# A change to a kernel

A Trainium2 kernel in Tile for eight cores. Each change is traced through the code before it is run; then its result is given, and at the end why.

## The inputs

From the reference program:

~~~python
kernel_name = 'mk_conv_seq_d2_conv_nchw256_e588f0'
~~~

The reference program's inputs, by name, type and shape, before any split over the cores:

~~~text
x: bfloat16 [8, 256, 128, 128]
L0_conv_pw1_w: bfloat16 [256, 256]
L0_conv_pw1_b: bfloat16 [256]
L0_conv_fc1_w: bfloat16 [512, 256]
L0_conv_fc1_b: bfloat16 [512]
L0_conv_fc2_w: bfloat16 [256, 512]
L0_conv_fc2_b: bfloat16 [256]
L0_conv_off_w: bfloat16 [6, 256]
L0_conv_off_b: bfloat16 [6]
L0_conv_dw3: bfloat16 [256, 1, 3, 3]
L0_conv_dw5: bfloat16 [256, 1, 5, 5]
L0_conv_dw7: bfloat16 [256, 1, 7, 7]
L0_conv_pw_w: bfloat16 [256, 768]
L0_conv_pw_b: bfloat16 [256]
L1_conv_w_in: bfloat16 [16, 256]
L1_conv_w_out: bfloat16 [256, 16]
~~~

## The kernel

This version passes the check below.

~~~python
import contextlib
import numpy as np
import concourse.bass as bass
from concourse import mybir
from concourse.libnrt import PhysicalAddress, get_dma_mask_from_physical, logical_to_physical_core_id
BF = mybir.dt.bfloat16
F32 = mybir.dt.float32
ACT = mybir.ActivationFunctionType
OP = mybir.AluOpType
AX = mybir.AxisListType
PI = float(np.pi)
BW = float(np.radians(15.0))
FAR = np.float32(np.float64(np.float32(PI)) - np.float64(np.float32(BW)))
if np.float64(FAR) < np.float64(np.float32(PI)) - np.float64(np.float32(BW)):
    FAR = np.nextafter(FAR, np.float32(4))
FAR = float(FAR)
NB = 5
RH = 70
WP = 136
def input_shard_spec():
    return {"x": (("core_a", "core_b"), None, None, None)}
def _consts():
    k = np.arange(128)
    sg = np.where(k < 64, k, k - 128).astype(np.float64)
    ky, kx = np.meshgrid(sg, sg, indexing="ij")
    theta = (np.arctan2(ky, kx) + np.pi).astype(np.float32)
    high = np.sqrt(ky * ky + kx * kx) > 0.3 * 64
    deg = np.degrees(np.arctan2(ky, kx) + np.pi) % 180.0
    bins = np.clip(np.ceil(deg - 1e-7).astype(int) - 1, 0, 179)
    oh = np.zeros((128, 128, 182), np.float32)
    i, j = np.indices((128, 128))
    wgt = high.astype(np.float32) / 16.0
    oh[i, j, bins] += 0.25 * wgt
    oh[i, j, bins + 1] += 0.5 * wgt
    oh[i, j, bins + 2] += 0.25 * wgt
    oh = oh[:, :, 1:181].transpose(1, 0, 2)
    half = oh[:, :65].copy()
    mir = (-k) % 128
    half[:, 1:64] += oh[mir][:, mir[1:64]]
    ph = 2 * np.pi * np.outer(k, k) / 128.0
    s = 1.0 / np.sqrt(128.0)
    c, sn = np.cos(ph) * s, np.sin(ph) * s
    A, B = slice(0, 65), slice(1, 64)
    dft = np.concatenate([
        c, -sn, c, sn], 1)
    d2 = np.concatenate([
        c[:, A], -sn[:, B], sn[:, A], c[:, B],
        sn[:, A], c[:, B], -c[:, A], sn[:, B]], 1)
    dft2 = np.stack([d2, np.concatenate([d2[64:], d2[:64]], 0)], 0)
    wt = np.full(65, 2.0)
    wt[[0, 64]] = 1.0
    cs = 0.8 * np.concatenate([wt[:, None] * c[A, :64], -2.0 * sn[B, :64]], 0)
    kyr = np.concatenate([np.arange(65), np.arange(1, 64)])
    th2 = np.stack([theta[A].T, theta[mir][:, mir][A].T], 1)
    hi2 = high[A].T
    geo = np.concatenate([th2.reshape(128, 130), np.where(hi2, 1.0, 1.25), hi2 * 0.25], 1).astype(np.float32)
    per = np.zeros((8, 128, 3), np.float32)
    for r in range(8):
        p = r % 2
        per[r, :, 0] = p
        per[r, :, 1] = 1 - p
        per[r, :, 2] = np.where((kyr * p) % 2, -1.0, 1.0)
    sbig = np.zeros((128, 153), np.float32)
    valid = np.zeros((128, 3), np.float32)
    for g in range(4):
        for d in range(7):
            sbig[32 * g + d, 32 * g + d + 25] = 1.0
        valid[32 * g:32 * g + 7, 0] = 1
        valid[32 * g + 1:32 * g + 6, 1] = 1
        valid[32 * g + 2:32 * g + 5, 2] = 1
    sel = np.zeros((128, 100), np.float32)
    for ch in range(128):
        g, kk, jj = ch // 32, (ch % 32) // 8, ch % 8
        for i3 in range(3):
            sel[ch, i3 * 32 + 8 * g + jj] = 1.0
        sel[ch, 96 + kk] = 1.0
    tri = (np.arange(256)[None, :] < np.arange(128)[:, None]).astype(np.float32)
    return dict(oh=half, dft=dft, dft2=dft2, cs=cs, geo=geo, per=per, sbig=sbig, valid=valid, sel=sel, tri=tri,
                ident=np.eye(128, dtype=np.float32))
ALL = [0, 1, 2, 3, 4, 5, 6, 7]
BANKS = {"A0": [0, 1, 4, 5, 6, 7], "A1": [0, 1], "S": [2, 3], "B": [0, 1], "C": ALL, "P": ALL, "E": [4, 5, 6, 7],
         "O0": ALL, "O1": ALL}
SL0 = [0, 7, 12]
NT = [7, 5, 3]
D0 = [0, 1, 2]
def kernel(tc, ins, outs):
    nc = tc.nc
    out = outs[0]
    C = _consts()
    bf = mybir.dt.np(BF) if hasattr(mybir.dt, "np") else None
    import ml_dtypes
    bfn = ml_dtypes.bfloat16
    groups = [list(range(8))]
    x = ins["x"]
    def const(name, arr, dt):
        return nc.inline_tensor(np.ascontiguousarray(arr.astype(bfn if dt == BF else np.float32)), name="c_" + name)
    spans, at = [], 0
    for k in range(65):
        used = np.nonzero(C["oh"][:, k].any(0))[0]
        lo, hi = (0, 180) if k < 4 else (int(used[0]) // 2 * 2, (int(used[-1]) + 2) // 2 * 2)
        spans.append((lo, hi, at))
        at += hi - lo
    c_oh = const("oh", np.concatenate([C["oh"][:, k, lo:hi] for k, (lo, hi, _) in enumerate(spans)], 1), BF)
    c_dft = const("dft", C["dft"], BF)
    c_dft2 = const("dft2", C["dft2"], BF)
    c_cs = const("cs", C["cs"], BF)
    c_geo = const("geo", C["geo"], F32)
    c_per = const("per", C["per"], F32)
    c_sbig = const("sbig", C["sbig"], BF)
    c_valid = const("valid", C["valid"], F32)
    c_sel = const("sel", C["sel"], F32)
    c_tri = const("tri", C["tri"], F32)
    c_idb = const("idb", C["ident"], BF)
    c_idf = const("idf", C["ident"], F32)
    pid_s = nc.sync.partition_id()
    pid_g = nc.gpsimd.partition_id()
    with tc.sbuf_pool(name="cst", bufs=1) as cst, tc.sbuf_pool(name="sml", bufs=1) as sml, \
            tc.psum_pool(name="ps", bufs=1) as psp, tc.sbuf_pool(name="big", bufs=1) as big:
        turn = {}
        def ps(kind, dt=F32):
            banks = BANKS[kind]
            n = turn.get(kind, 0)
            turn[kind] = n + 1
            return psp.tile([128, 512 if dt == F32 else 1024], dt, name="ps" + kind, offset=2048 * banks[n % len(banks)])
        def ps2():
            n = turn.get("pair", 0)
            turn["pair"] = n + 1
            return psp.tile([128, 1024], F32, name="pair", offset=4096 * (n % 4))
        lq = [nc.scalar]
        def ld(name, src, shape, dt):
            t = cst.tile(shape, dt, name="k_" + name)
            lq[0].dma_start(out=t[:], in_=src)
            return t
        def col(name, src, n):
            tb = cst.tile([128, n], BF, name="b_" + name)
            with nc.allow_non_contiguous_dma(reason="bias column"):
                lq[0].dma_start(out=tb[:], in_=src[:].rearrange("(a p) -> p a", p=128))
            t = cst.tile([128, n], F32, name="f_" + name)
            nc.vector.tensor_copy(t[:], tb[:])
            return t
        woff = [0]
        def wtile(shape, dt, name):
            t = big.tile(shape, dt, name=name, offset=woff[0])
            woff[0] += (int(np.prod(shape[1:])) * 2 + 31) // 32 * 32
            assert woff[0] <= O_SEL
            return t
        def nat(name, src, shape):
            t = wtile(shape, BF, name="w_" + name)
            lq[0].dma_start(out=t[:], in_=src)
            return t
        idb = ld("idb", c_idb[:, :], [128, 128], BF)
        pw1n = nat("pw1", ins["L0_conv_pw1_w"][:, :].rearrange("(a p) c -> p a c", p=128), [128, 2, 256])
        L = dict(x=x, big=big, pid_s=pid_s, xs={})
        load_x(nc, 0, L)
        pw1b = col("pw1b", ins["L0_conv_pw1_b"], 2)
        npw1b = cst.tile([128, 2], F32, name="npw1b")
        nc.vector.tensor_scalar(npw1b[:], pw1b[:], -1.0, None, OP.mult)
        hb = cst.tile([128, 2], F32, name="hb")
        per = cst.tile([128, 3], F32, name="k_per")
        nc.sync.dma_start(out=per[:], in_=c_per[bass.ds(pid_s, 1), :, :].rearrange("o p f -> (o p) f"))
        nc.vector.tensor_scalar(hb[:], per[:, 0:2], pw1b[:, 0:1], None, OP.mult)
        pw1T = cst.tile([128, 2, 256], BF, name="pw1T")
        def tp(src, m, dsts):
            p = ps("P", BF)
            k = src.shape[0]
            nc.tensor.transpose(p[0:m, 0:k], src, idb[0:k, 0:k])
            for d in dsts:
                nc.any.tensor_copy(d, p[0:m, 0:k])
        for oh in range(2):
            for cc in range(2):
                tp(pw1n[:, oh, cc * 128:cc * 128 + 128], 128,
                   [pw1T[:, cc, oh * 128:oh * 128 + 128]])
        L.update(locals())
        lq[0] = nc.sync
        idf = ld("idf", c_idf[:, :], [128, 128], F32)
        sbig = ld("sbig", c_sbig[:, :], [128, 153], BF)
        valid = ld("valid", c_valid[:, :], [128, 3], F32)
        selc = ld("sel", c_sel[:, :], [128, 100], F32)
        tri = ld("tri", c_tri[:, :], [128, 256], F32)
        geo = ld("geo", c_geo[:, :], [128, 260], F32)
        dft = ld("dft", c_dft[:, :], [128, 512], BF)
        dft2 = cst.tile([128, 512], BF, name="k_dft2")
        nc.sync.dma_start(out=dft2[:], in_=c_dft2[bass.ds(pid_s % 2, 1), :, :].rearrange("o p f -> (o p) f"))
        cs0 = ld("cs", c_cs[:, :], [128, 64], BF)
        cs = cst.tile([128, 64], BF, name="k_cs2")
        nc.vector.tensor_scalar(cs[:], cs0[:], per[:, 2:3], None, OP.mult)
        ones1 = cst.tile([1, 128], F32, name="ones1")
        nc.vector.memset(ones1[:], 1.0)
        pick = cst.tile([128, 128], F32, name="pick")
        nc.gpsimd.memset(pick[:], 0.0)
        for q in range(4):
            nc.gpsimd.memset(pick[32 * q:32 * q + 2, :], 1.0)
        assert O_HIST + 2 * at <= O_X, at
        O = big.tile([128, at], BF, name="O", offset=O_HIST)
        fc1b = col("fc1b", ins["L0_conv_fc1_b"], 4)
        pwb = col("pwb", ins["L0_conv_pw_b"], 2)
        def row(name, src, n):
            tb = cst.tile([1, n], BF, name="b_" + name)
            lq[0].dma_start(out=tb[:], in_=src[:].rearrange("(o a) -> o a", o=1))
            t = cst.tile([1, n], F32, name="f_" + name)
            nc.vector.tensor_copy(t[:], tb[:])
            return t
        fc2b = cst.tile([1, 256], BF, name="b_fc2b")
        nc.sync.dma_start(out=fc2b[:], in_=ins["L0_conv_fc2_b"][:].rearrange("(o a) -> o a", o=1))
        zero = cst.tile([128, 64], BF, name="zero")
        nc.gpsimd.memset(zero[:], 0.0)
        ones1b = cst.tile([1, 128], BF, name="ones1b")
        nc.vector.memset(ones1b[:], 1.0)
        offb = row("offb", ins["L0_conv_off_b"], 6)
        fc1T = cst.tile([128, 2, 512], BF, name="fc1T")
        fc2T = cst.tile([128, 4, 256], BF, name="fc2T")
        offT = cst.tile([128, 2, 6], F32, name="offT")
        PT = cst.tile([96, 4, 256], BF, name="PT")
        winT = cst.tile([128, 2, 16], BF, name="winT")
        woT = cst.tile([128, 2, 128], BF, name="woT")
        bwk = cst.tile([128, 15, 32], BF, name="bwk")
        fc1n = nat("fc1", ins["L0_conv_fc1_w"][:, :].rearrange("(a p) c -> p a c", p=128), [128, 4, 256])
        fc2n = nat("fc2", ins["L0_conv_fc2_w"][:, :].rearrange("(a p) c -> p a c", p=128), [128, 2, 512])
        offn = nat("off", ins["L0_conv_off_w"][:, :], [6, 256])
        pwn = nat("pw", ins["L0_conv_pw_w"][:, 0:384].rearrange("(a p) c -> p a c", p=128), [128, 2, 384])
        winn = nat("win", ins["L1_conv_w_in"][:, :], [16, 256])
        won = wtile([128, 2, 4, 32], BF, name="won")
        nc.vector.memset(won[:], 0.0)
        wor = nat("wo", ins["L1_conv_w_out"][:, :].rearrange("(a p) c -> p a c", p=128), [128, 2, 16])
        for q in range(4):
            nc.vector.tensor_copy(won[:, :, q, 0:16], wor[:])
        dwz = wtile([128, 15, 4, 32], BF, name="dwz")
        nc.gpsimd.memset(dwz[:], 0.0)
        for i, nm in enumerate(["dw7", "dw5", "dw3"]):
            n = NT[i]
            t = nat(nm, ins["L0_conv_" + nm][0:128, 0, :, :], [128, n, n])
            nc.vector.tensor_copy(dwz[:, SL0[i]:SL0[i] + n, :, D0[i]:D0[i] + n],
                                  t[:].unsqueeze(2).to_broadcast([128, n, 4, n]))
        L.update(locals())
        st0 = phase_a(nc, tc, 0, L)
        for ot in range(4):
            for cc in range(2):
                tp(fc1n[:, ot, cc * 128:cc * 128 + 128], 128, [fc1T[:, cc, ot * 128:ot * 128 + 128]])
        for oh in range(2):
            for kt in range(4):
                tp(fc2n[:, oh, kt * 128:kt * 128 + 128], 128, [fc2T[:, kt, oh * 128:oh * 128 + 128]])
        for cc in range(2):
            tp(offn[:, cc * 128:cc * 128 + 128], 128, [offT[:, cc, :]])
            tp(winn[:, cc * 128:cc * 128 + 128], 128, [winT[:, cc, :]])
            tp(won[:, cc, :, :].rearrange("p a b -> p (a b)"), 128, [woT[:, cc, :]])
        nc.sync.dma_start(out=O[:], in_=c_oh[:, :])
        pwr = wtile([128, 2, 4, 3, 4, 8], BF, name="pwr")
        for oh in range(2):
            for i in range(3):
                nc.vector.tensor_copy(
                    pwr[:, oh, :, i, :, :].rearrange("p k g j -> p g k j"),
                    pwn[:, oh, (2 - i) * 128:(3 - i) * 128].rearrange("p (g k j) -> p g k j", g=4, k=4))
            for k in range(4):
                tp(pwr[:, oh, k].rearrange("p i g j -> p (i g j)"), 96, [PT[:, k, oh * 128:oh * 128 + 128]])
        for s0, s1 in ((0, 8), (8, 15)):
            p = ps("P", BF)
            for sl in range(s0, s1):
                nc.tensor.transpose(p[:, (sl - s0) * 128:(sl - s0) * 128 + 128],
                                    dwz[:, sl].rearrange("p g d -> p (g d)"), idb[:])
            pv = p[:, 0:(s1 - s0) * 128].rearrange("p (s c) -> p s c", c=128)
            for g in range(4):
                nc.any.tensor_copy(bwk[32 * g:32 * g + 32, s0:s1, :], pv[32 * g:32 * g + 32, :, 32 * g:32 * g + 32])
        L.update(locals())
        for rnd in range(2):
            if rnd == 0:
                flip_x(nc, tc, st0, None, (slice(0, 18),))
                wkt = phase_b(nc, tc, 0, L, st0)
                flip_x(nc, tc, st0, L["mean_done"], (slice(18, 36),))
                gated = start_gate(nc, tc, L)
            xr = phase_c(nc, tc, rnd, L, wkt, gated)
            xe = phase_e(nc, tc, rnd, L, xr)
            if rnd == 0:
                L["xr_first"] = xr
                st1 = phase_a(nc, tc, 1, L)
                wkt = phase_b(nc, tc, 1, L, st1)
            last = out_stage(nc, tc, rnd, L, xr, xe)
            if rnd == 0:
                gated = start_gate(nc, tc, L)
                flip_x(nc, tc, st1, last)
            (send_by_dram if rnd == 0 else send_by_sbuf)(nc, tc, rnd, L, xr)
O_SEL = 28928
O_TMP = 48512
O_HIST = 55296
O_X = 73184
O_Y0 = 96224
O_Y1 = 116704
O_T = 137184
O_S = 158688
YAT = [[0, 17408, 34816, O_X], [0, O_Y0, 17408, O_X]]
XAT = [[(O_S, O_S + 8192), (O_Y0, O_Y0 + 8192)], [(O_T, O_T + 10752), (O_Y1, O_Y1 + 8192)]]
YSAT = [[O_Y0, O_Y1], [O_Y1, 34816]]
POOL = mybir.EngineType.Pool
def unpack(L, names):
    return [L[n] for n in names.split()]
def phys(arm, logical):
    return logical_to_physical_core_id(logical, arm.node_id_4, trn_type="TRN2")
def pair_swap(nc, tc, groups, dst, src):
    with tc.collective(replica_groups=groups, shared_outs=[dst], sems=1, alternate_barrier_sems=True) as cc:
        for arm in tc.SwitchCoreId([POOL]):
            tgt = phys(arm, arm.logical ^ 1)
            pa = PhysicalAddress.from_phys(tgt, node_id=arm.node_id_4)
            cc.remote_dma(dst, src, remote_sem=cc.sems[0], pid=pa.pnc, routing_id=pa.rid,
                          dma_engine_mask=get_dma_mask_from_physical(arm.pa.phys, tgt))
        cc.wait_inc(cc.sems[0], 16, acquire=[dst])
def load_x(nc, rnd, L):
    if rnd in L["xs"]:
        return L["xs"][rnd]
    x, big, pid_s = unpack(L, "x big pid_s")
    xs = big.tile([128, 2, RH, 128], BF, name="xs", offset=O_Y1)
    half = pid_s % 2
    for cc in range(2):
        cr = slice(cc * 128, cc * 128 + 128)
        nc.sync.dma_start(out=xs[:, cc, 0:3, :], in_=x[rnd, cr, 61:64, :])
        nc.sync.dma_start(out=xs[:, cc, 67:70, :], in_=x[rnd, cr, 64:67, :])
    for q in range(4):
        for cc in range(2):
            cr = slice(cc * 128, cc * 128 + 128)
            nc.sync.dma_start(out=xs[:, cc, 3 + 16 * q:19 + 16 * q, :],
                              in_=x[rnd, cr, bass.ds(half * 64 + 16 * q, 16), :])
    L["xs"][rnd] = xs
    return xs
def phase_a(nc, tc, rnd, L):
    ps, sml, big, per, hb, idb, pw1T, pw1b, npw1b, groups = unpack(
        L, "ps sml big per hb idb pw1T pw1b npw1b groups")
    xs = load_x(nc, rnd, L)
    self_ = big.tile([128, 36, WP], F32, name="sel", offset=O_SEL)
    sel = self_[:].bitcast(BF).rearrange("p h (w t) -> p h t w", t=2)
    X = big.tile([128, NB, 32, 36], F32, name="X", offset=O_X)
    nc.gpsimd.memset(self_[:, :, 0:3], 0.0)
    nc.gpsimd.memset(self_[:, :, 131:136], 0.0)
    nc.gpsimd.memset(self_[:, 0], 0.0)
    nc.gpsimd.memset(self_[:, 35], 0.0)
    st = sml.tile([128, 48], F32, name="st")
    own = sml.tile([128, 4], F32, name="own")
    oth = sml.tile([128, 4], F32, name="oth")
    junk = sml.tile([128, 2, 512], BF, name="junk")
    sx = [ps("S") for _ in range(1 + rnd)]
    def halo(r0, fl):
        p = ps("A%d" % rnd)
        for cc in range(2):
            nc.tensor.matmul(p[:, 0:384], lhsT=pw1T[:, cc, 0:128],
                             rhs=xs[:, cc, r0:r0 + 3, :].rearrange("p a b -> p (a b)"), start=cc == 0, stop=cc == 1)
        pv = p[:, 0:384].rearrange("p (a b) -> p a b", a=3)
        for a in range(3):
            r = r0 + a + 1
            nc.scalar.activation(sel[:, r // 2, r % 2, 3:131], pv[:, a], ACT.Relu, bias=hb[:, fl:fl + 1],
                                 scale=per[:, fl:fl + 1])
    halo(0, 0)
    halo(67, 1)
    for q in range(16):
        r0 = 3 + 4 * q
        for oh in range(2):
            p = ps("A%d" % rnd)
            for cc in range(2):
                nc.tensor.matmul(p[:], lhsT=pw1T[:, cc, oh * 128:oh * 128 + 128],
                                 rhs=xs[:, cc, r0:r0 + 4, :].rearrange("p a b -> p (a b)"), start=cc == 0, stop=cc == 1)
            if oh == 0:
                last = nc.scalar.activation(sel[:, (r0 + 1) // 2:(r0 + 5) // 2, :, 3:131],
                                            p[:].rearrange("p (a t b) -> p a t b", a=2, t=2), ACT.Relu,
                                     bias=pw1b[:, 0:1], scale=1.0, accum_out=st[:, q:q + 1])
            elif rnd == 0 or q % 2 == 0:
                nc.vector.tensor_scalar(p[:], p[:], npw1b[:, 1:2], None, OP.max, OP.add, accum_out=st[:, 16 + q:17 + q])
            else:
                nc.scalar.activation(p[:], p[:], ACT.Relu, bias=pw1b[:, 1:2], scale=1.0, accum_out=st[:, 16 + q:17 + q])
        for cc in range(len(sx)):
            nc.tensor.matmul(sx[cc][:], lhsT=idb[:], rhs=xs[:, cc, r0:r0 + 4, :].rearrange("p a b -> p (a b)"),
                             start=q == 0, stop=q == 15)
        if rnd == 0 and q % 2 == 0:
            nc.scalar.activation(junk[:, 0], xs[:, 1, r0:r0 + 4, :].rearrange("p a b -> p (a b)"), ACT.Identity,
                                 accum_out=st[:, 32 + q:33 + q])
        elif rnd == 0:
            nc.vector.tensor_scalar(junk[:, 1], xs[:, 1, r0:r0 + 4, :].rearrange("p a b -> p (a b)"), 1.0, None, OP.mult,
                                    OP.add, accum_out=st[:, 32 + q:33 + q])
        if q == 11 and rnd == 0:
            L["a0_done"] = last.ins
    nc.vector.reduce_sum(own[:, 2:3], st[:, 0:16], axis=AX.X)
    nc.vector.reduce_sum(own[:, 3:4], st[:, 16:32], axis=AX.X)
    nc.vector.reduce_sum(own[:, 0:1], sx[0][:], axis=AX.X)
    nc.vector.reduce_sum(own[:, 1:2], st[:, 32:48] if rnd == 0 else sx[1][:], axis=AX.X)
    pair_swap(nc, tc, groups, oth[:], own[:])
    return own, oth, X, self_
def flip_x(nc, tc, st, after, halves=(slice(0, 18), slice(18, 36))):
    _, _, X, sel = st
    with tc.issue_after(after) if after else contextlib.nullcontext():
        for hs in halves:
            for b in range(NB):
                nc.vector.transpose(X[:, b, :, hs].rearrange("p c h -> p h c"), sel[:, hs, 26 * b:26 * b + 32])
def phase_b(nc, tc, rnd, L, sts):
    ps, sml, big, pw1b, offT, offb, bwk, valid, ones1, zero = unpack(L, "ps sml big pw1b offT offb bwk valid ones1 zero")
    own, oth, X, _ = sts
    T = []
    for a in range(2):
        t = big.tile([128, 8 * 21 * 32], BF, name="T%d" % a, offset=O_T + a * 10752)
        if a == 0:
            nc.scalar.copy(t[:].rearrange("p (a b) -> p a b", b=64), zero[:].unsqueeze(1).to_broadcast([128, 84, 64]))
        else:
            nc.gpsimd.memset(t[:], 0.0)
        T.append(t)
    mean = sml.tile([128, 4], F32, name="mean")
    nc.vector.tensor_tensor(mean[:], own[:], oth[:], OP.add)
    L["mean_done"] = nc.vector.tensor_scalar(mean[:], mean[:], 1.0 / 16384.0, None, OP.mult).ins
    nc.vector.scalar_tensor_tensor(out=mean[:, 3:4], in0=pw1b[:, 1:2], scalar=1.0 if rnd == 0 else 0.5, in1=mean[:, 3:4],
                                   op0=OP.mult, op1=OP.add)
    g2b = big.tile([128, 2, 128], F32, name="g2b", offset=O_TMP)
    nc.vector.tensor_copy(g2b[:], mean[:, 2:4].unsqueeze(2).to_broadcast([128, 2, 128]))
    p = ps("B")
    for cc in range(2):
        nc.tensor.matmul(p[:, 0:6], lhsT=g2b[:, cc, :], rhs=offT[:, cc, :], start=cc == 0, stop=False)
    nc.tensor.matmul(p[:, 0:6], lhsT=ones1[:], rhs=offb[:], start=False, stop=True)
    offs = sml.tile([128, 6], F32, name="offs")
    warm = sml.tile([128, 1], F32, name="warm")
    nc.scalar.activation(warm[:], own[:, 3:4], ACT.Sigmoid)
    nc.scalar.activation(offs[:], p[:, 0:6], ACT.Tanh)
    s1 = sml.tile([128, 6], F32, name="s1")
    ov = offs[:].rearrange("p (i t) -> p i t", t=2)
    nc.scalar.activation(s1[:, 0:3], ov[:, :, 0], ACT.Sigmoid)
    nc.scalar.activation(s1[:, 3:6], ov[:, :, 1], ACT.Tanh)
    nc.vector.tensor_scalar(s1[:, 0:3], s1[:, 0:3], 1.0, None, OP.add)
    wk = sml.tile([128, 15, 32], BF, name="wk")
    for i in range(3):
        src = 2 - i
        nc.vector.tensor_tensor(s1[:, 3 + src:4 + src], s1[:, 3 + src:4 + src], valid[:, i:i + 1], OP.mult)
        nc.vector.tensor_scalar(wk[:, SL0[i]:SL0[i] + NT[i], :], bwk[:, SL0[i]:SL0[i] + NT[i], :],
                                s1[:, src:src + 1], s1[:, 3 + src:4 + src], OP.mult, OP.add)
    L["mean"] = mean
    return X, T, wk
def split3(nc, sml, src, n, name):
    t = sml.tile([128, n, 3], BF, name=name)
    r = sml.tile([128, n, 2], F32, name=name + "r")
    nc.vector.tensor_copy(t[:, :, 0], src)
    nc.vector.tensor_tensor(r[:, :, 0], src, t[:, :, 0], OP.subtract)
    nc.vector.tensor_copy(t[:, :, 1], r[:, :, 0])
    nc.vector.tensor_tensor(t[:, :, 2], r[:, :, 0], t[:, :, 1], OP.subtract)
    return t
def gate(nc, tc, L, Pm):
    ps2, sml, big, idf, pw1T, pw1b, fc1T, fc1b, fc2T, fc2b, PT, selc, tri, ones1b, mean = unpack(
        L, "ps2 sml big idf pw1T pw1b fc1T fc1b fc2T fc2b PT selc tri ones1b mean")
    hidb = big.tile([128, 4, 3, 128], BF, name="hidb", offset=25856)
    srep = big.tile([128, 256], F32, name="srep", offset=O_TMP + 1024)
    j2 = big.tile([128, 256], F32, name="j2", offset=O_TMP + 2048)
    gap = sml.tile([128, 2], F32, name="gap")
    m3 = split3(nc, sml, mean[:, 0:2], 2, "m3")
    p = ps2()
    for oh in range(2):
        for cc in range(2):
            nc.tensor.matmul(p[:, 4 * oh:4 * oh + 3], lhsT=pw1T[:, cc, oh * 128:oh * 128 + 128], rhs=m3[:, cc, :],
                             start=cc == 0, stop=cc == 1)
    nc.vector.reduce_sum(gap[:], p[:, 0:8].rearrange("p (o t) -> p o t", t=4)[:, :, 0:3], axis=AX.X)
    nc.vector.tensor_tensor(gap[:], gap[:], pw1b[:], OP.add)
    g3 = split3(nc, sml, gap[:], 2, "g3")
    yield
    hid = sml.tile([128, 4], F32, name="hid")
    p = ps2()
    for ot in range(4):
        for cc in range(2):
            nc.tensor.matmul(p[:, 4 * ot:4 * ot + 3], lhsT=fc1T[:, cc, ot * 128:ot * 128 + 128], rhs=g3[:, cc, :],
                             start=cc == 0, stop=cc == 1)
    nc.vector.reduce_sum(hid[:], p[:, 0:16].rearrange("p (o t) -> p o t", t=4)[:, :, 0:3], axis=AX.X)
    nc.vector.tensor_tensor(hid[:], hid[:], fc1b[:], OP.add)
    nc.vector.tensor_scalar(hid[:], hid[:], 0.0, None, OP.max)
    h3 = split3(nc, sml, hid[:], 4, "h3")
    nc.vector.tensor_copy(hidb[:], h3[:].unsqueeze(3).to_broadcast([128, 4, 3, 128]))
    yield
    p = ps2()
    for kt in range(4):
        for t in range(3):
            nc.tensor.matmul(p[:, 0:256], lhsT=hidb[:, kt, t, :], rhs=fc2T[:, kt, :], start=kt + t == 0, stop=False)
    nc.tensor.matmul(p[:, 0:256], lhsT=ones1b[:], rhs=fc2b[:], start=False, stop=True)
    nc.scalar.activation(srep[:], p[:, 0:256], ACT.Sigmoid)
    yield
    sown = sml.tile([128, 4], F32, name="sown")
    nc.vector.scalar_tensor_tensor(out=j2[:, 0:128], in0=srep[:, 0:128], scalar=1.0, in1=idf[:], op0=OP.mult,
                                   op1=OP.mult, accum_out=sown[:, 0:1])
    nc.vector.tensor_scalar(j2[:], srep[:], sown[:, 0:1], None, OP.is_gt, OP.add, accum_out=sown[:, 1:2])
    nc.vector.scalar_tensor_tensor(out=j2[:], in0=srep[:], scalar=sown[:, 0:1], in1=tri[:], op0=OP.is_equal,
                                   op1=OP.mult, accum_out=sown[:, 2:3])
    mask = sml.tile([128, 5], F32, name="mask")
    nc.vector.tensor_tensor(sown[:, 3:4], sown[:, 1:2], sown[:, 2:3], OP.add)
    nc.vector.tensor_scalar(mask[:, 4:5], sown[:, 3:4], 127.5, None, OP.is_lt)
    nc.vector.tensor_scalar(mask[:, 0:4], selc[:, 96:100], mask[:, 4:5], None, OP.mult)
    yield
    p = ps2()
    nc.tensor.matmul(p[0:96, 0:4], lhsT=selc[:, 0:96], rhs=mask[:, 0:4], start=True, stop=True)
    maskp = sml.tile([96, 4], F32, name="maskp")
    nc.vector.tensor_copy(maskp[:], p[0:96, 0:4])
    for k in range(4):
        nc.gpsimd.tensor_scalar(Pm[:, k, :], PT[:, k, :], maskp[:, k:k + 1], None, OP.mult)
    yield
def start_gate(nc, tc, L):
    Pm = L["sml"].tile([96, 4, 256], BF, name="Pm")
    steps = gate(nc, tc, L, Pm)
    next(steps)
    return Pm, steps
def phase_c(nc, tc, rnd, L, wkt, gated):
    x, ps, ps2, sml, big, sbig, pwb, pid_g, pid_s, idb = unpack(L, "x ps ps2 sml big sbig pwb pid_g pid_s idb")
    X, T, wk = wkt
    X = X[:].bitcast(BF)
    Y = [big.tile([96, 32, WP], F32, name="Y%d" % k, offset=YAT[rnd][k]) for k in range(4)]
    Yv = [t[:].bitcast(BF).rearrange("p h (w t) -> p h t w", t=2) for t in Y]
    oy = YSAT[rnd]
    Pm, steps = gated
    def toeplitz(k, n):
        Tv = T[k % 2][:].rearrange("p (c d i w) -> p c d i w", c=8, d=7, i=3)
        w0 = 8 * n
        nw = min(8, 26 - w0)
        p = ps2()
        for a in range(nw):
            nc.tensor.matmul(p[:, a * 128:a * 128 + 120], lhsT=sbig[:, 25 - w0 - a:153 - w0 - a],
                             rhs=wk[:, :, 8 * k:8 * k + 8], start=True, stop=True)
        pv = p[:, 0:nw * 128].rearrange("p (w t) -> p w t", t=128)[:, :, 0:120].rearrange("p w (s c) -> p c s w", c=8)
        for i in range(3):
            dst = Tv[:, :, D0[i]:D0[i] + NT[i], i, w0:w0 + nw]
            src = pv[:, :, SL0[i]:SL0[i] + NT[i], :]
            if k == 0 and i < 2:
                nc.scalar.copy(dst, src)
            else:
                nc.vector.tensor_copy(dst, src)
    def flip(k, ys, r0, nr):
        yv = ys[:].bitcast(F32).rearrange("p c (b h) -> p b h c", b=NB)
        return [lambda b=b: nc.vector.transpose(Y[k][:, r0:r0 + nr, 26 * b:26 * b + 32], yv[:, b, r0:r0 + nr])
                for b in range(NB)]
    for n in range(4):
        toeplitz(0, n)
    todo = []
    with tc.manual_schedule(engines={mybir.EngineType.PE, mybir.EngineType.DVE, mybir.EngineType.Activation}):
        for k in range(4):
            Tk = T[k % 2]
            ys = big.tile([96, 32, 320], BF, name="ys%d" % (k % 2), offset=oy[k % 2])
            for jj in range(8):
                pg = [ps2() for _ in range(2)]
                for dy in range(7):
                    base = (jj * 7 + dy) * 96
                    for g in range(4):
                        pr = slice(32 * g, 32 * g + 32)
                        nc.tensor.matmul(pg[g // 2][0:96, 512 * (g % 2):512 * (g % 2) + 320], lhsT=Tk[pr, base:base + 96],
                                         rhs=X[pr, :, 8 * k + jj, dy + 1:dy + 65],
                                         start=dy == 0, stop=dy == 6, tile_position=(32 * g, 0))
                yv = ys[:].rearrange("p (g j) n -> p g j n", g=4)
                for u in range(2):
                    nc.scalar.copy(yv[:, 2 * u:2 * u + 2, jj, :], pg[u][0:96, :].rearrange("p (g n) -> p g n", n=512)[:, :, 0:320])
                if k < 3 and jj < 4:
                    toeplitz(k + 1, jj)
                if k == 0 and jj % 2 == 0:
                    next(steps)
                for _ in range((1, 1, 2, 1, 2, 1, 2, 0)[jj] if todo else 0):
                    todo.pop(0)()
            assert not todo
            todo = flip(k, ys, 0, 16) + flip(k, ys, 16, 16) if k < 3 else []
    if rnd == 1:
        gone = sml.tile([96, 1], F32, name="gone")
        after = nc.gpsimd.tensor_copy(gone[:], Y[0][:, 31, 0:1]).ins
    else:
        after = L["a0_done"]
    xr = [[None, None], [None, None]]
    for q in range(2):
        for oh in range(2):
            t = big.tile([128, 32, 128], BF, name="xr%d_%d" % (oh, q), offset=XAT[rnd][oh][q])
            eng, hf = (nc.sync, pid_s % 2) if rnd == 0 else (nc.gpsimd, pid_g % 2)
            with tc.issue_after(after):
                eng.dma_start(out=t[:], in_=x[rnd, oh * 128:oh * 128 + 128, bass.ds(hf * 64 + 32 * q, 32), :])
            xr[oh][q] = t
    def pointwise(oh, r16):
        for q in range(4 * r16, 4 * r16 + 4):
            p = ps("P")
            xv = rows(xr[oh], 4 * q, 4 * q + 4)
            for k in range(4):
                nc.tensor.matmul(p[:], lhsT=Pm[:, k, oh * 128:oh * 128 + 128], rhs=Yv[k][:, 2 * q:2 * q + 2, :, 0:128],
                                 start=k == 0, stop=k == 3)
            nc.vector.scalar_tensor_tensor(out=xv, in0=p[:], scalar=pwb[:, oh:oh + 1], in1=xv, op0=OP.add, op1=OP.add)
    for f in flip(3, ys, 0, 8):
        f()
    pointwise(0, 0)
    for f in flip(3, ys, 8, 8):
        f()
    pointwise(0, 1)
    for f in flip(3, ys, 16, 8):
        f()
    pointwise(1, 0)
    pointwise(1, 1)
    for f in flip(3, ys, 24, 8):
        f()
    for r16 in (2, 3):
        for oh in range(2):
            pointwise(oh, r16)
    return xr
def phase_e(nc, tc, rnd, L, xr):
    ps, sml, big, winT, cs, O, spans, dft, dft2, geo, pick, groups = unpack(
        L, "ps sml big winT cs O spans dft dft2 geo pick groups")
    F = big.tile([128, 16, 256], BF, name="F", offset=0)
    G = big.tile([128, 16, 256], BF, name="G", offset=8192)
    xpo = big.tile([128, 1024], BF, name="xpo", offset=16384)
    xpe = big.tile([128, 1024], BF, name="xpe", offset=18432)
    for hh in range(2):
        p = ps("E")
        for h in range(32):
            for cc in range(2):
                nc.tensor.matmul(p[:, h * 16:h * 16 + 16], lhsT=xr[cc][hh][:, h, :], rhs=winT[:, cc, :],
                                 start=cc == 0, stop=cc == 1)
        nc.vector.tensor_copy(xpo[:, hh * 512:hh * 512 + 512], p[:])
    pair_swap(nc, tc, groups, xpe[:], xpo[:])
    if rnd == 1:
        send_late(nc, tc, L, L["xr_first"])
    xa = sml.tile([128, 16, 128], BF, name="xa")
    nc.scalar.copy(xa[:, :, 0:64], xpo[:].rearrange("p (h m) -> p m h", m=16))
    nc.vector.tensor_copy(xa[:, :, 64:128], xpe[:].rearrange("p (h m) -> p m h", m=16))
    for m2 in range(8):
        p = ps("E")
        for a in range(2):
            nc.tensor.matmul(p[:, 256 * a:256 * a + 256], lhsT=xa[:, 2 * m2 + a, :], rhs=dft[:, 0:256], start=True, stop=True)
        gv = G[:, 2 * m2:2 * m2 + 2, :].rearrange("p a b -> p (a b)")
        if m2 % 2:
            nc.vector.tensor_copy(gv, p[:])
        else:
            nc.scalar.copy(gv, p[:])
    ss = big.tile([128, 16, 65], F32, name="ss", offset=24704)
    for m2 in range(8):
        p = ps("E")
        for a in range(2):
            m = 2 * m2 + a
            nc.tensor.matmul(p[:, 256 * a:256 * a + 256], lhsT=G[:, m, 0:128], rhs=dft2[:, 0:256], start=True, stop=False)
            nc.tensor.matmul(p[:, 256 * a:256 * a + 256], lhsT=G[:, m, 128:256], rhs=dft2[:, 256:512], start=False, stop=True)
        sq = big.tile([128, 2, 2, 128], F32, name="sq%d" % (m2 % 2), offset=20608 + 2048 * (m2 % 2))
        nc.scalar.activation(sq[:].rearrange("p a r b -> p (a r b)"), p[:], ACT.Square)
        (nc.scalar.copy if m2 in (2, 5) else nc.vector.tensor_copy)(F[:, 2 * m2:2 * m2 + 2].rearrange("p a b -> p (a b)"), p[:])
        nc.vector.tensor_tensor(ss[:, 2 * m2:2 * m2 + 2, :], sq[:, :, 0, 0:65], sq[:, :, 1, 0:65], OP.add)
    W = sml.tile([128, 2, 65], F32, name="W")
    for a, (m0, m1) in enumerate(((0, 10), (10, 16))):
        nc.scalar.activation(ss[:, m0:m1], ss[:, m0:m1], ACT.Sqrt)
        nc.vector.reduce_sum(W[:, a], ss[:, m0:m1].rearrange("p m k -> p k m"), axis=AX.X)
    nc.vector.tensor_tensor(W[:, 0], W[:, 0], W[:, 1], OP.add)
    whl = sml.tile([128, 80, 2], BF, name="whl")
    nc.vector.memset(whl[:, 65:80, :], 0.0)
    nc.vector.tensor_copy(whl[:, 0:65, 0], W[:, 0])
    nc.vector.tensor_tensor(whl[:, 0:65, 1], W[:, 0], whl[:, 0:65, 0], OP.subtract)
    p = ps("E")
    for k in range(65):
        q = k % 4
        lo, hi, at = spans[k]
        nc.tensor.matmul(p[32 * q:32 * q + 32, lo:hi], lhsT=whl[:, k:k + 16, :].rearrange("p a b -> p (a b)"),
                         rhs=O[:, at:at + hi - lo],
                         start=k < 4, stop=k > 60, tile_position=(0, 32 * q))
    used = [0]
    def tmp(shape, dt=F32):
        n = int(np.prod(shape[1:])) * 4
        n = (n + 31) // 32 * 32
        t = big.tile(shape, dt, name="pk%d" % used[0], offset=12320 + used[0])
        used[0] += n
        assert used[0] <= 8192 - 4128 + 4224 + 4096
        return t
    e2 = tmp([128, 180])
    nc.vector.tensor_copy(e2[:], p[:, 0:180])
    p = ps("E")
    nc.tensor.matmul(p[:, 0:180], lhsT=pick[:], rhs=e2[:], start=True, stop=True)
    ep = tmp([128, 182])
    sc = tmp([128, 16])
    pk = tmp([128, 180])
    v = tmp([128, 180])
    e = ep[:, 1:181]
    nc.scalar.copy(ep[:, 0:1], p[:, 179:180])
    nc.scalar.copy(ep[:, 181:182], p[:, 0:1])
    nc.vector.tensor_scalar(e, p[:, 0:180], 1.0, None, OP.mult, OP.add, accum_out=sc[:, 0:1])
    nc.vector.tensor_scalar(sc[:, 0:1], sc[:, 0:1], 1.0 / 180.0, None, OP.mult)
    nc.vector.tensor_tensor(v[:], ep[:, 0:180], ep[:, 2:182], OP.max)
    nc.vector.scalar_tensor_tensor(out=pk[:], in0=v[:], scalar=sc[:, 0:1], in1=e, op0=OP.max, op1=OP.is_lt,
                                   accum_out=sc[:, 1:2])
    nc.vector.tensor_scalar(sc[:, 2:3], sc[:, 1:2], 0.5, None, OP.is_lt)
    nc.vector.scalar_tensor_tensor(out=v[:], in0=pk[:], scalar=sc[:, 2:3], in1=e, op0=OP.add, op1=OP.mult)
    m8 = tmp([128, 8])
    i8 = tmp([128, 8], mybir.dt.uint32)
    f8 = tmp([128, 8])
    nc.vector.max(m8[:], v[:])
    nc.vector.max_index(i8[:], m8[:], v[:])
    nc.vector.tensor_scalar(sc[:, 4:5], sc[:, 1:2], 1.5, None, OP.is_gt)
    nc.vector.tensor_copy(f8[:], i8[:])
    nc.vector.scalar_tensor_tensor(out=sc[:, 5:6], in0=f8[:, 1:2], scalar=f8[:, 0:1], in1=sc[:, 4:5], op0=OP.subtract,
                                   op1=OP.mult)
    nc.vector.tensor_tensor(f8[:, 1:2], sc[:, 5:6], f8[:, 0:1], OP.add)
    nc.vector.tensor_scalar(sc[:, 8:10], f8[:, 0:2], 0.5, -PI / 180.0, OP.add, OP.mult)
    d = tmp([128, 2, 130])
    near = tmp([128, 2, 130])
    for a in range(2):
        nc.scalar.activation(d[:, a], geo[:, 0:130], ACT.Abs, bias=sc[:, 8 + a:9 + a], scale=1.0)
    nc.vector.tensor_scalar(near[:], d[:], BW, None, OP.is_le)
    nc.vector.scalar_tensor_tensor(out=near[:], in0=d[:], scalar=FAR, in1=near[:], op0=OP.is_ge, op1=OP.max)
    en = near[:, 0]
    nc.vector.tensor_tensor(en, en, near[:, 1], OP.max)
    gain = sml.tile([128, 256], BF, name="gain")
    g0 = gain[:, 0:65]
    nc.vector.tensor_tensor(g0, en[:, 0:65], en[:, 65:130], OP.add)
    nc.vector.tensor_tensor(g0, g0, geo[:, 195:260], OP.mult)
    nc.vector.tensor_tensor(g0, g0, geo[:, 130:195], OP.add)
    nc.vector.tensor_copy(gain[:, 65:128], gain[:, 1:64])
    nc.vector.tensor_copy(gain[:, 128:256], gain[:, 0:128])
    for q in range(4):
        nc.vector.tensor_tensor(F[:, 4 * q:4 * q + 4], F[:, 4 * q:4 * q + 4],
                                gain[:].unsqueeze(1).to_broadcast([128, 4, 256]), OP.mult)
    H = big.tile([128, 129, 16], BF, name="H", offset=8192)
    nc.vector.memset(H[:, 128, :], 0.0)
    for m4 in range(4):
        p = ps("E")
        for a in range(4):
            m = 4 * m4 + a
            nc.tensor.matmul(p[:, 128 * a:128 * a + 128], lhsT=F[:, m, 0:128], rhs=dft[:, 256:384], start=True, stop=False)
            nc.tensor.matmul(p[:, 128 * a:128 * a + 128], lhsT=F[:, m, 128:256], rhs=dft[:, 384:512], start=False, stop=True)
        hv = H[:, 0:128, 4 * m4:4 * m4 + 4].rearrange("p w m -> p m w")
        pv = p[:].rearrange("p (m w) -> p m w", m=4)
        if m4 % 2:
            nc.vector.tensor_copy(hv, pv)
        else:
            nc.scalar.copy(hv, pv)
    xe = big.tile([128, 64, 32], BF, name="xe", offset=12320)
    for wb in range(4):
        p = ps("E")
        for wl in range(8):
            for q in range(4):
                w = 32 * q + 8 * wb + wl
                nc.tensor.matmul(p[32 * q:32 * q + 32, 64 * wl:64 * wl + 64],
                                 lhsT=H[:, w:w + 2, :].rearrange("p a b -> p (a b)"),
                                 rhs=cs[:], start=True, stop=True, tile_position=(0, 32 * q))
        ev = xe[:, :, 8 * wb:8 * wb + 8].rearrange("p h w -> p w h")
        pv = p[:].rearrange("p (w h) -> p w h", h=64)
        if wb % 2:
            nc.vector.tensor_copy(ev, pv)
        else:
            nc.scalar.copy(ev, pv)
    return xe
def out_stage(nc, tc, rnd, L, xr, xe):
    ps, woT, idb = unpack(L, "ps woT idb")
    by_act = (0, 2)
    for oh in (1, 0):
        for q4 in range(4):
            pp = [ps("O%d" % rnd) for _ in range(4)]
            xo = [xr[oh][q4 // 2][:, 16 * (q4 % 2):16 * (q4 % 2) + 16, 32 * q:32 * q + 32] for q in range(4)]
            for q in by_act:
                nc.tensor.matmul(pp[q][:], lhsT=idb[:], rhs=xo[q], start=True, stop=False)
            for q in range(4):
                nc.tensor.matmul(pp[q][:], lhsT=woT[32 * q:32 * q + 16, oh, :],
                                 rhs=xe[32 * q:32 * q + 16, 16 * q4:16 * q4 + 16, :].rearrange("p a b -> p (a b)"),
                                 start=q not in by_act, stop=True, tile_position=(32 * q, 0))
            for q in range(4):
                pv = pp[q][:].rearrange("p (a b) -> p a b", b=32)
                if q in by_act:
                    nc.scalar.copy(xo[q], pv)
                else:
                    last = nc.vector.tensor_tensor(xo[q], pv, xo[q], OP.add)
    return last.ins
class Stores:
    def __init__(self, nc, tc, depth):
        self.nc, self.tc, self.depth, self.names = nc, tc, depth, []
    def put(self, dst, src):
        d = self.nc.sync.dma_start(out=dst, in_=src)
        if len(self.names) >= self.depth:
            self.tc.add_manual_dep(d.ins, self.names[-self.depth],
                                   mybir.DependencyInfo(mybir.DependencyClass.Sync, mybir.DependencyReason.DATA),
                                   reason="stores in flight")
        self.names.append(d.ins.name)
def rows(halves, a, b):
    return halves[a // 32][:, a % 32:a % 32 + b - a, :].rearrange("p a b -> p (a b)")
def chunk(halves, q4):
    return rows(halves, 16 * q4, 16 * q4 + 16)
def out_chunk(out, rnd, r, oh, q4):
    h0 = 64 * (r % 2) + 16 * q4
    return out[2 * (r // 2) + rnd, oh * 128:oh * 128 + 128, h0:h0 + 16, :].rearrange("c a b -> c (a b)")
def root_of(arm):
    rank = arm.logical % 8
    tgt = phys(arm, arm.logical - rank)
    return rank, PhysicalAddress.from_phys(tgt, node_id=arm.node_id_4), get_dma_mask_from_physical(arm.pa.phys, tgt)
def out_rows(out, rnd, r, oh, a, b):
    h0 = 64 * (r % 2)
    return out[2 * (r // 2) + rnd, oh * 128:oh * 128 + 128, h0 + a:h0 + b, :].rearrange("c a b -> c (a b)")
def send_by_dram(nc, tc, rnd, L, xr):
    out, groups, pid_s, big = unpack(L, "out groups pid_s big")
    slots = [big.tile([128, 1536], BF, name="sa%d" % i, offset=o)
             for i, o in enumerate([0, 3072, 6144, 9216, 16640, 19712, 22784])]
    cuts = [(1, 12, 32), (1, 32, 48), (1, 48, 64), (0, 0, 16), (0, 16, 32)]
    rv = [nc.dram_tensor("rv%d" % i, [8, 128, (b - a) * 128], BF) for i, (_, a, b) in enumerate(cuts)]
    parts = [(0, 1, 0, 12, xr[1], lambda r: slots[r - 1][:])]
    for n, (oh, a, b) in enumerate(cuts):
        parts.append((n + 1, oh, a, b, xr[oh], lambda r, t=rv[n]: t[r]))
    def exchange(ohs, sems, flat):
        with tc.collective(replica_groups=groups, shared_outs=flat, sems=len(sems), alternate_barrier_sems=True) as cc:
            for oh in ohs:
                for arm in tc.SwitchCoreId([POOL]):
                    rank, pa, mask = root_of(arm)
                    mine = [p for p in parts if p[0] in sems and p[1] == oh]
                    if rank:
                        for sem, _, a, b, src, dst in mine:
                            cc.remote_dma(dst(rank), rows(src, a, b), remote_sem=cc.sems[sems.index(sem)], pid=pa.pnc,
                                          routing_id=pa.rid, dma_engine_mask=mask)
                    else:
                        if oh == ohs[0]:
                            cc.wait_entry_barrier(synchronizes=flat)
                        for sem in sorted({p[0] for p in mine}):
                            cc.wait_inc(cc.sems[sems.index(sem)], sum(p[0] == sem for p in mine) * (3 * 16 + 4 * 8),
                                        acquire=[t[:] for t in slots] if sem == 0 else [rv[sem - 1][:]])
    def own(oh):
        for q4 in range(4):
            with tc.If(pid_s == 0):
                nc.sync.dma_start(out=out_chunk(out, rnd, 0, oh, q4), in_=chunk(xr[oh], q4))
    def received(sem):
        with tc.If(pid_s == 0):
            st = Stores(nc, tc, 2 if sem < 3 else 4)
            for _, oh, a, b, _, dst in [p for p in parts if p[0] == sem]:
                for r in range(1, 8):
                    step = b - a if sem < 3 else 8
                    for c in range(a, b, step):
                        st.put(out_rows(out, rnd, r, oh, c, c + step), dst(r)[:, (c - a) * 128:(c - a + step) * 128])
    with tc.manual_schedule(engines={mybir.EngineType.SP}):
        own(1)
        exchange([1], [0], [t[:] for t in slots])
        exchange([1, 0], list(range(1, 6)), [t[:] for t in rv])
        received(0)
        own(0)
        for sem in range(1, 6):
            received(sem)
def send_late(nc, tc, L, xr):
    out, groups, pid_s, big = unpack(L, "out groups pid_s big")
    at = [o + 4096 * i for o, n in ((O_X, 5), (O_Y0, 3), (30720, 6)) for i in range(n)]
    slots = [[big.tile([128, 2048], BF, name="sl%d_%d" % (j, r), offset=at[7 * j + r]) for r in range(7)] for j in range(2)]
    flat = [t[:] for s in slots for t in s]
    with tc.collective(replica_groups=groups, shared_outs=flat, sems=2, alternate_barrier_sems=True) as cc:
        for arm in tc.SwitchCoreId([POOL]):
            rank, pa, mask = root_of(arm)
            if rank == 0:
                cc.wait_entry_barrier(synchronizes=flat)
            for j in range(2):
                if rank:
                    cc.remote_dma(slots[j][rank - 1][:], chunk(xr[0], 2 + j), remote_sem=cc.sems[j], pid=pa.pnc,
                                  routing_id=pa.rid, dma_engine_mask=mask)
                else:
                    cc.wait_inc(cc.sems[j], 3 * 16 + 4 * 8, acquire=[t[:] for t in slots[j]])
    with tc.manual_schedule(engines={mybir.EngineType.SP}):
        for j in range(2):
            with tc.If(pid_s == 0):
                st = Stores(nc, tc, 3)
                for r in range(1, 8):
                    st.put(out_chunk(out, 0, r, 0, 2 + j), slots[j][r - 1][:])
def send_by_sbuf(nc, tc, rnd, L, xr):
    out, groups, pid_s, big = unpack(L, "out groups pid_s big")
    A = [o + 4096 * i for o, n in ((O_X, 5), (O_Y0, 5), (O_S, 4)) for i in range(n)]
    B = [4096 * i for i in range(14)]
    C = [57344 + 2048 * i for i in range(7)]
    def half(unit, h):
        return [o + 2048 * h for o in unit]
    trips = [[(8, half(u, h)) for u in (A[:7], A[7:]) for h in range(2)],
             [(8, half(u, h)) for u in (B[:7], B[7:]) for h in range(2)] + [(8, C), (8, half(A[:7], 0))],
             [(8, at) for at in (half(A[:7], 1), half(A[7:], 0), half(A[7:], 1), half(B[:7], 0), half(B[:7], 1),
                                 half(B[7:], 0))]]
    with tc.manual_schedule(engines={mybir.EngineType.SP}):
        for oh in (1, 0):
            for q4 in range(4):
                with tc.If(pid_s == 0):
                    nc.sync.dma_start(out=out_chunk(out, rnd, 0, oh, q4), in_=chunk(xr[oh], q4))
        g = 0
        for n, trip in enumerate(trips):
            parts = []
            for j, (nr, at) in enumerate(trip):
                slots = [big.tile([128, nr * 128], BF, name="rs%d_%d_%d" % (n, j, r), offset=at[r]) for r in range(7)]
                parts.append((1 - g // 64, g % 64, nr, slots))
                g += nr
            flat = [t[:] for part in parts for t in part[3]]
            with tc.collective(replica_groups=groups, shared_outs=flat, sems=len(parts), alternate_barrier_sems=True) as cc:
                for arm in tc.SwitchCoreId([POOL]):
                    rank, pa, mask = root_of(arm)
                    if rank == 0:
                        cc.wait_entry_barrier(synchronizes=flat)
                    for j, (oh, a, nr, slots) in enumerate(parts):
                        if rank:
                            cc.remote_dma(slots[rank - 1][:], rows(xr[oh], a, a + nr), remote_sem=cc.sems[j],
                                          pid=pa.pnc, routing_id=pa.rid, dma_engine_mask=mask)
                        else:
                            cc.wait_inc(cc.sems[j], 3 * 16 + 4 * 8, acquire=[t[:] for t in slots])
            for oh, a, nr, slots in parts:
                with tc.If(pid_s == 0):
                    st = Stores(nc, tc, 5 if nr == 8 else 3)
                    for r in range(1, 8):
                        st.put(out_rows(out, rnd, r, oh, a, a + nr), slots[r - 1][:])
~~~

## The check

Each version is built for the chip and then run in the instruction-level simulator with its race detector on. The run must end, and the outputs must be finite and agree with the reference within bounds. A version can fail by a data race, a semaphore race, a deadlock, NaN or inf, wrong values, a read of memory that it has not written, or a refusal by the build. The simulator fills memory that was never written with NaN and refuses most reads of bytes that still belong to an earlier tile. Tile gives a tile its slot at its first write; tiles of one tag take their slots in the order in which the code first writes them, while other ready work may be reordered; a deadlock over slots is found when the kernel is built.

## Change 1, to the kernel above

~~~diff
--- before.py
+++ after.py
@@ -540,7 +540,7 @@
                     nc.scalar.copy(yv[:, 2 * u:2 * u + 2, jj, :], pg[u][0:96, :].rearrange("p (g n) -> p g n", n=512)[:, :, 0:320])
                 if k < 3 and jj < 4:
                     toeplitz(k + 1, jj)
-                if k == 0 and jj % 2 == 0:
+                if k == 0 and jj in (3, 5, 6, 7):
                     next(steps)
                 for _ in range((1, 1, 2, 1, 2, 1, 2, 0)[jj] if todo else 0):
                     todo.pop(0)()
~~~

### Trace

1. The diff has one hunk, in `phase_c`. The call `next(steps)` during `k == 0` moves from jj = 0, 2, 4, 6 to jj = 3, 5, 6, 7. It touches the gate's stages 2 to 5: tiles `hid`, `h3`, `hidb`, `srep`, `j2`, `sown`, `mask`, `maskp`, `Pm`, and the turn order of the four `ps2()` bank pairs. No shape, semaphore or pool size changes.

2. Are all stages still run, and no more? `gate` has five `yield` lines. `start_gate` takes the first with `next(steps)`. The new tuple has four members, so calls two to five reach the last `yield` after the `Pm` loop. There is no StopIteration, and every `Pm[:, k, :]` is written. The order is jj=3 `hid`/`hidb`, jj=5 `srep`, jj=6 `mask`, jj=7 `maskp` and `Pm`. Both rounds use the same loop with their own generator.

3. PSUM rotation in round 0. Number 0 is the gate's first stage and 1-4 are `toeplitz(0, n)`. Then jj0 takes 5,6 for `pg` and 7 for toeplitz; jj1 takes 8-10; jj2 takes 11-13; jj3 takes 14,15,16 and the gate 17; jj4 takes 18,19; jj5 takes 20,21 and the gate 22; jj6 takes 23,24 (the mask stage takes none); jj7 takes 25,26 and the gate 27. k=1 starts at 28. The old placement also ended at 27, so later pairs are unmoved.

4. Does any pair get a new owner while the old one is still needed? A pair returns after four allocations. Each `pg` pair is filled and copied by `nc.scalar.copy(yv...` before the toeplitz or gate call in the same jj. Each gate pair is written and drained inside one stage. Number 17 (pair 1) is read by `reduce_sum(hid[:]...`, and its next owner is 21 in jj5. Every earlier reader precedes the next writer in program order, and the tile dependency supplies the wait. Groups in number 17 use columns 4*ot, one finishing before the next starts, so a cleared bit harms no open partial sum.

5. SBUF overlays in round 0. `hidb` is 4*3*128*2 = 3072 bytes at 25856..28928, inside Y1 (17408..34816). Y1 is first written by `flip(1, ...)`, whose `todo` is popped at k=2. `srep` is 49536..50560 and `j2` 50560..51584, both inside Y2 (34816..52224), written during k=3. Their last uses are in k=0, at jj=5 and jj=6, on DVE and PE queues held in program order. The overlays stay ordered.

6. Round 1 is closer: `YSAT[1]` puts `ys1` at 34816..55296, over `srep` and `j2`. `ys1` is first written by ACT at k=1, jj=0, while `j2` is now used at k=0, jj=6. Could ACT claim those bytes before DVE does? That ACT copy needs the k=1 `pg` matmuls. PE runs those after the jj=7 gate matmul, `rhs=mask[:, 0:4]`. `mask` depends on `sown`, filled by the `accum_out` of all three `j2` instructions, which also read `srep`. So the last use comes first on every engine interleaving. The k=0 `ys0` is at 116704, clear of both; Y0 (0..17408) misses `hidb`, and Y2 there (17408..34816) is written only at k=3.

7. Can the delayed stages make a cycle? Stage 2 needs `g3`, made before the loop. Stage 3 on PE needs `hidb` from DVE at jj=3; stage 5 needs `mask` from DVE at jj=6. Each dependency points back in the listed order. At k=0 `todo` is empty, so no flip stands between them on DVE.

8. Is `Pm` ready for its readers? It is written by `nc.gpsimd.tensor_scalar(Pm[:, k, :], PT...` after `maskp`. Both operands are SBUF, which suits GpSimd, barred from PSUM by the Trainium skill's PSUM page; the PSUM read into `maskp` is on VectorE. The readers are `pointwise` matmuls after all four k trips, and they carry a tile dependency on `Pm`. In round 1 the new `Pm` waits only for round 0's `pointwise` reads. The later `gone` copy on GpSimd needs Y0 from k=1, which does not need `Pm`.

9. **Weighing**: no count or SBUF byte range changes ownership order, and the pairs from 28 on are unmoved. The riskiest access is `j2` at jj=6 against round 1's `ys1`; the jj=7 matmul reading `mask`, ahead of k=1 on PE, closes it. The values computed are the same, so the forecast is a pass.

Verdict before the run: it passes the check (chance of passing: 95 in 100).

### Result

The version passed the check.

## Why change 1 passed

A near version deadlocked:

~~~text
concourse.bass_interp.DeadlockException: Deadlock detected!
Tile ys1_8262 (needed by I-8293, InstTensorCopy from kernel.py::540) is waiting for a slot of tag 'offset=34816 bytes=20480 bufs=1 align_bytes=32' of pool 'big' (bufs=1); live tiles on the bytes of that tag's free slots: srep_4546.
Tile pair_8309 (needed by I-8312, InstMatmult from kernel.py::535) is waiting for a slot of tag 'offset=12288 bytes=4096 bufs=1 align_bytes=32' of pool 'ps' (bufs=1); all of that tag's slots are held by pair_8263.
If the tiles on a line above must be live at the same time, raise bufs= for their tag or give some of them another tag.
[cut]
~~~

From that version to this one:

~~~diff
--- before.py
+++ after.py
@@ -541,5 +541,5 @@
                 if k < 3 and jj < 4:
                     toeplitz(k + 1, jj)
-                if k < 2 and jj in (4, 6):
+                if k == 0 and jj in (3, 5, 6, 7):
                     next(steps)
                 for _ in range((1, 1, 2, 1, 2, 1, 2, 0)[jj] if todo else 0):
~~~

In round 1 `YSAT[1]` puts `ys1` at 34816..55296, over `srep` (49536..50560) and `j2` (50560..51584). ACT first writes `ys1` at k=1, jj=0. `manual_schedule` fixes the order on each of PE, DVE and ACT, so the last reader of `srep` must not stand behind that write. `if k == 0 and jj in (3, 5, 6, 7):` ensures it: the three `j2` instructions run at k=0, jj=6, and the `mask` matmul at jj=7, all ahead of k=1.

The near line, `if k < 2 and jj in (4, 6):`, made `srep` at k=0, jj=6 but read it only at k=1, jj=4. The message names both sides: `ys1_8262` waits on `srep_4546`, and PE waits for `pair_8309`, whose slot `pair_8263` holds. Counted from 0 within the round (a round takes 84 pairs, a multiple of four, so round 1 falls on the same slots), k=1 of that version starts at pair 27 (offset 12288). Pair 31, the second `pg` of jj=1, needs the same slot. Pair 27 cannot be drained until `ys1` has its bytes, and the `srep` reads at k=1, jj=4 stand behind this in the fixed order: on DVE they follow the copies of `toeplitz(2, 1)`, whose matmuls follow the blocked I-8312 on PE. The rule comes from the message and the code: under a fixed engine order, a tile's last use must not stand behind the first write of the tile that overlays it, on its own engine or through blocked work on another.

On a chip. No chip run of this version is shown, and a pass in the simulator leaves that open.

The trace in hindsight. The forecast was right. Step 6 decided it: it found the round 1 overlay of `ys1` on `srep` and `j2` and closed it with the jj=7 `mask` matmul ahead of k=1 on PE. The near deadlock is on the same bytes.

Step 5 is loose in "Their last uses are in k=0, at jj=5 and jj=6". Read of `srep` and `j2` alone it is false: ACT writes `srep` at jj=5, and DVE last reads it at jj=6, where `j2` is also used. It holds only if `hidb`, which PE last reads at jj=5, is counted in. The conclusion stands.

The pair numbers 0 to 27 in step 3 and the byte ranges recount correctly. The pass settles steps 5 to 7 for the simulator. No step rested on left-out lines.

To carry over. When steps of a generator move inside a manually scheduled loop, find the last use, read or write, of each scratch tile it holds and check, round by round with that round's offsets, that it comes before the first write of any tile placed on the same bytes.
